# A change to a kernel

A Trainium2 kernel in Tile. Each change is traced through the code before it is run; then its result is given, and at the end why.

## The reference

~~~python
import numpy as np
import jax
import jax.numpy as jnp
def _softmax(x, axis=-1):
    return jax.nn.softmax(x, axis=axis)
def _gelu(x):
    return jax.nn.gelu(x, approximate=True)
def _silu(x):
    return jax.nn.silu(x)
def _sigmoid(x):
    return jax.nn.sigmoid(x)
def _layernorm(x, axis=-1, eps=1e-05):
    m = jnp.mean(x, axis=axis, keepdims=True)
    v = jnp.var(x, axis=axis, keepdims=True)
    return (x - m) / jnp.sqrt(v + eps)
def _scatter_add(tgt, idx, src, axis=0):
    return tgt.at[idx].add(src)
def _segment_sum(src, seg, n):
    return jax.ops.segment_sum(src, seg, n)
kernel_name = 'mk_seq_postln_d1_jaxref_r4_233e1b'
def setup_inputs(seed: int=0):
    np.random.seed(seed)
    _w = jnp.asarray
    def _L0_attn_setup():
        import jax, jax.numpy as jnp
        import numpy as np
        D_MODEL = 512
        HEADS = 16
        HEAD_DIM = D_MODEL // HEADS
        key = jax.random.key(seed)
        k1, k2, k3 = jax.random.split(key, 3)
        B, S = (1, 512)
        x = jax.random.normal(k1, (B, S, D_MODEL), dtype=jnp.float32)
        Wqkv_w = jax.random.normal(k2, (D_MODEL + 2 * HEAD_DIM, D_MODEL), dtype=jnp.float32) * D_MODEL ** (-0.5)
        Wqkv_b = jnp.zeros((D_MODEL + 2 * HEAD_DIM,), dtype=jnp.float32)
        out_w = jax.random.normal(k3, (D_MODEL, D_MODEL), dtype=jnp.float32) * D_MODEL ** (-0.5)
        out_b = jnp.zeros((D_MODEL,), dtype=jnp.float32)
        return {'x': x, 'Wqkv_w': Wqkv_w, 'Wqkv_b': Wqkv_b, 'out_w': out_w, 'out_b': out_b}
    _L0_attn_in = _L0_attn_setup()
    def _L0_ffn_setup():
        import jax, jax.numpy as jnp
        import numpy as np
        B, S, D, E, FF, TOPK = (4, 512, 512, 8, 128, 2)
        key = jax.random.key(seed)
        k0, k1, k2, k3, k4 = jax.random.split(key, 5)
        x = jax.random.normal(k0, (B, S, D), dtype=jnp.float32)
        router_w = jax.random.normal(k1, (E, D), dtype=jnp.float32) * 0.02
        w1 = jax.random.normal(k2, (E, D, FF), dtype=jnp.float32) * 0.02
        w2 = jax.random.normal(k3, (E, FF, D), dtype=jnp.float32) * 0.02
        w3 = jax.random.normal(k4, (E, D, FF), dtype=jnp.float32) * 0.02
        return {'x': x, 'router_w': router_w, 'w1': w1, 'w2': w2, 'w3': w3}
    _L0_ffn_in = _L0_ffn_setup()
    _d = {'L0_attn_x': _L0_attn_in['x'], 'L0_attn_Wqkv_w': _L0_attn_in['Wqkv_w'], 'L0_attn_Wqkv_b': _L0_attn_in['Wqkv_b'], 'L0_attn_out_w': _L0_attn_in['out_w'], 'L0_attn_out_b': _L0_attn_in['out_b'], 'L0_ffn_router_w': _L0_ffn_in['router_w'], 'L0_ffn_w1': _L0_ffn_in['w1'], 'L0_ffn_w2': _L0_ffn_in['w2'], 'L0_ffn_w3': _L0_ffn_in['w3']}
    _x0 = _d['L0_attn_x']
    _d['L0_attn_x'] = jax.random.normal(jax.random.fold_in(jax.random.key(seed), 1), (2, 2048, 512), dtype=_x0.dtype)
    del _x0
    return _d
def reference(L0_attn_x, L0_attn_Wqkv_w, L0_attn_Wqkv_b, L0_attn_out_w, L0_attn_out_b, L0_ffn_router_w, L0_ffn_w1, L0_ffn_w2, L0_ffn_w3):
    def _L0_attn_ref(x, Wqkv_w, Wqkv_b, out_w, out_b):
        import jax, jax.numpy as jnp
        import numpy as np
        D_MODEL = 512
        HEADS = 16
        HEAD_DIM = D_MODEL // HEADS
        B, S, _ = x.shape
        qkv = jnp.einsum('bsd,ed->bse', x, Wqkv_w) + Wqkv_b
        q = qkv[..., :D_MODEL]
        k = qkv[..., D_MODEL:D_MODEL + HEAD_DIM]
        v = qkv[..., D_MODEL + HEAD_DIM:]
        q = q.reshape(B, S, HEADS, HEAD_DIM)
        scale = 1.0 / np.sqrt(HEAD_DIM)
        scores = jnp.einsum('bqhd,bkd->bhqk', q, k) * scale
        min_val = jnp.finfo(scores.dtype).min
        causal = jnp.tril(jnp.ones((S, S), dtype=bool))
        scores = jnp.where(causal[None, None], scores, min_val)
        attn = jax.nn.softmax(scores, axis=-1)
        ctx = jnp.einsum('bhqk,bkd->bqhd', attn, v)
        ctx = ctx.reshape(B, S, D_MODEL)
        out = jnp.einsum('bsd,ed->bse', ctx, out_w) + out_b
        return out
    def _L0_ffn_ref(x, router_w, w1, w2, w3):
        import jax, jax.numpy as jnp
        import numpy as np
        B, S, D, E, FF, TOPK = (4, 512, 512, 8, 128, 2)
        bsz, seq, dim = x.shape
        num_experts = router_w.shape[0]
        x_flat = x.reshape(-1, dim)
        expert_scores = x_flat @ router_w.T
        top_scores, selected = jax.lax.top_k(expert_scores, TOPK)
        top_scores = jax.nn.softmax(top_scores.astype(jnp.float32), axis=-1).astype(x.dtype)
        flat_expert_idx = selected.reshape(-1)
        num_tokens_per_expert = jnp.bincount(flat_expert_idx, length=num_experts)
        sorted_indices = jnp.argsort(flat_expert_idx, stable=True)
        scatter_indices = sorted_indices // TOPK
        x_gathered = x_flat[scatter_indices]
        scores_sorted = top_scores.reshape(-1)[sorted_indices]
        xb = x_gathered.astype(jnp.bfloat16)
        gs = num_tokens_per_expert.astype(jnp.int32)
        w1b = w1.astype(jnp.bfloat16)
        w2b = w2.astype(jnp.bfloat16)
        w3b = w3.astype(jnp.bfloat16)
        x1 = jax.lax.ragged_dot(xb, w1b, gs)
        x3 = jax.lax.ragged_dot(xb, w3b, gs)
        h = jax.nn.silu(x1) * x3
        routed = jax.lax.ragged_dot(h, w2b, gs).astype(x.dtype)
        weighted = routed * scores_sorted[:, None]
        out_flat = jnp.zeros_like(x_flat).at[scatter_indices].add(weighted)
        return out_flat.reshape(bsz, seq, dim)
    x = L0_attn_x
    x = _layernorm(x + _L0_attn_ref(x, L0_attn_Wqkv_w, L0_attn_Wqkv_b, L0_attn_out_w, L0_attn_out_b), axis=-1)
    x = _layernorm(x + _L0_ffn_ref(x, L0_ffn_router_w, L0_ffn_w1, L0_ffn_w2, L0_ffn_w3), axis=-1)
    return x
_drawn_inputs = setup_inputs
def setup_inputs(seed=0):
    import zlib
    import numpy as np
    out = dict(_drawn_inputs(seed))
    spreads = {'L0_attn_Wqkv_b': (0.0, 0.1), 'L0_attn_out_b': (0.0, 0.1)}
    factors = {'L0_ffn_router_w': 3.723, 'L0_ffn_w1': 3.29, 'L0_ffn_w2': 3.215, 'L0_ffn_w3': 3.214}
    for name, (base, spread) in spreads.items():
        noise = np.random.default_rng([zlib.crc32(name.encode()), seed]).standard_normal(out[name].shape)
        drawn = base * np.exp(spread * noise) if base else spread * noise
        out[name] = jnp.asarray(drawn.astype(out[name].dtype))
    for name, factor in factors.items():
        out[name] = (out[name] * factor).astype(out[name].dtype)
    return out
~~~

## The kernel

This version passes the check below. Parts that the changes do not touch are left out, as marked.

~~~python
import math
from contextlib import ExitStack
import concourse.bass as bass
import concourse.tile as tile
from concourse import mybir
from concourse._compat import with_exitstack
from concourse.masks import make_identity
F32 = mybir.dt.float32
BF16 = mybir.dt.bfloat16
U32 = mybir.dt.uint32
I32 = mybir.dt.int32
AF = mybir.ActivationFunctionType
ALU = mybir.AluOpType
AX = mybir.AxisListType
PSUM = bass.MemoryType.PSUM
P = 128
HD = 32
NG = 4
TG = 4
GT = TG * P
MASKED = -1.0e30
EPS = 1e-5
# ... lines 23 to 29 stand in the diff
class Due:
    def __init__(self, event, work):
        self.event, self.work = event, work
class Token:
    def __init__(self, ring):
        self.ring, self.at, self.slot = ring, None, None
class step:
    def __init__(self, eng, us, acquire=(), after=(), prio=None, due=None, lat=None, open_=False, either=()):
        self.eng, self.us, self.acquire, self.after = eng, us, acquire, after
        self.prio, self.due, self.lat, self.open_ = prio, due, lat, open_
# ... lines 40 to 50 stand in the diff
        self.now = self.end = 0.0
        self.event = 0
        self.count = 0
        self.dues = []
        self.held = {}
    def spawn(self, gen):
        self.advance(gen, None)
    def advance(self, gen, got):
        end = self.end
# ... lines 60 to 63 left out
        lat = s.lat if s.lat is not None else -self.LAT[PE] if s.open_ else 0.0
        self.count += 1
        if s.due is not None and s.due not in self.dues:
            self.dues.append(s.due)
            self.dues.sort(key=lambda d: d.event)
        self.parked.append((s, end + lat, self.count, gen))
    def mark(self, *name):
# ... lines 71 to 108 stand in the diff
            if j >= 0:
                if tokens[j].at is None:
                    return None
                at = max(at, tokens[j].at)
# ... lines 113 to 119 left out
        best = None
        for rings in [list(s.acquire)] + [list(r) for r in s.either]:
# ... lines 122 to 125 left out
    def prio(self, s, urgent):
        if s.prio is not None:
            return s.prio
        if s.due is None:
            return 0.0
        if s.due.event <= urgent:
            return -0.5 - 0.3 * s.open_ + 1e-4 * s.due.event
        return 2.0 - 0.5 * s.open_ + 1e-3 * s.due.event
    def run(self):
        while self.parked:
# ... lines 136 to 152 left out
            eng = min(first, key=lambda e: first[e])
            t0 = first[eng]
            best = min(
# ... lines 156 to 166 stand in the diff
                        break
            self.issue(*best)
    def issue(self, t, p):
        s, _, _, gen = p
        self.parked.remove(p)
        self.now, self.end = t, t + s.us
# ... lines 173 to 181 left out
    def __init__(self, tc, engine):
        self.tc, self.engine = tc, engine
# ... lines 184 to 199 left out
):
    nc = tc.nc
    B, S, D = x.shape
    E, _, FF = w1.shape
    NHH = D // P
    NDC = D // P
    GPB = S // GT
    NGRP = B * GPB
# ... lines 208 to 213 stand in the diff
    def quad(g):
        return slice(g * HD, (g + 1) * HD)
    pe, act, vec, gps = (
        InOrder(tc, e) for e in (nc.tensor, nc.scalar, nc.vector, nc.gpsimd)
    )
    mm, tr = pe.matmul, pe.transpose
    ident = const.tile([P, P], F32, name="ident")
# ... lines 221 to 226 left out
    nc.vector.memset(ones, 1.0)
    iota_e = const.tile([P, TG, E], F32, name="iota_e")
    nc.gpsimd.iota(
# ... lines 230 to 235 stand in the diff
    fine = const.tile([P, NT, D // HD], F32, name="fine")
    bq_sb = const.tile([P, NHH], F32, name="bq_sb")
    bkv_sb = const.tile([P, 1], F32, name="bkv_sb")
    bo_sb = const.tile([P, D], F32, name="bo_sb")
    wqT = wts.tile([P, NDC, D], F32, name="wqT")
    wkvT = wts.tile([P, NDC, NG, HD], F32, name="wkvT")
    woT = wts.tile([P, NHH, D], F32, name="woT")
    wrT = wts.tile([P, NDC, HD], F32, name="wrT")
# ... lines 244 to 257 stand in the diff
        psm = es.enter_context(tc.tile_pool(name="psm", bufs=1, space=PSUM))
        if full:
            fin = es.enter_context(tc.tile_pool(name="full", bufs=1))
# ... lines 261 to 270 left out
            shifts = []
            for i in range(3):
# ... lines 273 to 281 stand in the diff
            got = None
            while True:
# ... lines 284 to 286 left out
                    return
                s.prio = -3.0
# ... lines 289 to 297 stand in the diff
                n, k = shape[1:]
                return ap[:, : n * k].rearrange("p (n k) -> p n k", n=n)
            return ap[:, : shape[1]]
        def heads(ap):
# ... lines 302 to 309 stand in the diff
                (ms[:1], slice(0, NG - 1), three), (ms[1:], slice(NG - 1, NG), one[:, None]),
# ... lines 311 to 321 stand in the diff
                nc.scalar.dma_start(nat["wq"][:, hh, :], wqkv[hh * P : (hh + 1) * P, :])
            act.activation(warm, ones[:, :1], AF.Exp)
        def turn_biases():
# ... lines 325 to 341 left out
            )
            yield step(DVE, 0.3)
# ... lines 344 to 350 stand in the diff
            t = bank(m)
            tr(t[:, : 2 * HD], nat["wkv"][:, dc * P : (dc + 1) * P], ident[: 2 * HD, : 2 * HD])
# ... lines 353 to 380 left out
        def load_experts():
            for w_sb, w in ((w1_sb, w1), (w3_sb, w3)):
                for dc in range(NDC):
                    gps.dma_start(
                        w_sb[:, dc, :, :],
                        w[:, dc * P : (dc + 1) * P, :].rearrange("e p f -> p e f"),
# ... lines 387 to 412 stand in the diff
                    p_t.rearrange("p (c k) -> p c k", c=NDC),
                )
                free(m)
                mark("xT", G, t)
            (h_xT,) = yield step(SP, 0.0, ["xT"])
            st["xT"] = st_x[G] = grp.tile([P, NDC, GT], F32, tag="xT", name="xT")
# ... lines 419 to 491 left out
            qTs[G] = grp.tile([P, TG, NHH, P], F32, tag="qT", name="qT", bufs=2)
# ... lines 493 to 581 left out
            shT = shTs[T] = att.tile([P, NHH, P], BF16, tag="shT", name="shT", bufs=3)
# ... lines 583 to 585 left out
        def layernorm(y, last=False):
            mv = sml.tile([P, 2], F32, tag="mv", name="mv")
            s = sml.tile([P, 6], F32, tag="st", name="st")
            vec.bn_stats(s, y)
            vec.bn_aggr(mv, s)
            r = sml.tile([P, 1], F32, tag="r", name="r")
            yield step(POOL, 0.5 if last else 2.0, prio=-1.0)
            gps.tensor_scalar(r, mv[:, 1:2], EPS, None, ALU.add)
            gps.tensor_tensor(r, r, neg_half[:, 0:1], ALU.pow)
            if last:
                yield step(DVE, 0.4)
            (vec if last else gps).tensor_scalar(y, y, mv[:, 0:1], r, ALU.subtract, ALU.mult)
        x1s, x1_held = {}, {}
        def after(T, terms, c_sb, h_c):
            G, t = divmod(T, TG)
# ... lines 601 to 607 stand in the diff
            m, h_l = yield step(PE, 1.0 * len(terms), ["m", "lT"], due=due)
            p_l = bank(m, F32, (P, NHH, P))
            for i, (e, h) in enumerate(terms):
                for g in range(NG):
                    mm(
                        p_l[quad(g), :, :], ones, e[:, g, :, :],
                        start=(i == 0), stop=(i == len(terms) - 1),
# ... lines 615 to 621 stand in the diff
            rl = sml.tile([P, D // HD], F32, tag="rl", name="rl")
# ... lines 623 to 629 stand in the diff
            free(h_l)
            free(h_c)
            for hh in range(NHH):
# ... lines 633 to 637 left out
                else:
                    yield step(PE, 0.95, due=due, open_=True)
                mm(
# ... lines 641 to 677 stand in the diff
                m, st["h_x1T", t] = yield step(
                    PE, 0.6, ["m", "x1T"], due=due, after=[("wr",)]
# ... lines 680 to 688 stand in the diff
                if n > 1:
                    yield step(POOL, 1.2)
# ... lines 691 to 706 left out
                scT = sml.tile([P, P], F32, tag="scT", name="scT", bufs=1)
# ... lines 708 to 716 left out
                sc = sml.tile([P, TG, E], F32, tag="sc", name="sc")
# ... lines 718 to 725 left out
                den = sml.tile([P, TG], F32, tag="den", name="den")
# ... lines 727 to 733 left out
                idf = sml.tile([P, TG, 2], F32, tag="idf", name="idf")
# ... lines 735 to 753 left out
            def up(t, j):
                es_ = slice(j * EB, (j + 1) * EB)
                acq = ["m", "a"] + ["h"] * (j == 0)
                got = yield step(
                    PE, 0.96, acq, due=due,
                    after=[("x1b", G, t)] + [("gate", G, ts[0])] * (n > 1) + ([("up", G, t - 1, 1)] if t > ts[0] and j == 0 else [])
                    + ([("up", G, t, 0)] if j else []),
                )
# ... lines 762 to 768 stand in the diff
                        p1, x1b[:, dc, t * P : (t + 1) * P],
                        w1_sb[:, dc, es_, :].rearrange("p e f -> p (e f)"),
                        start=(dc == 0), stop=(dc == NDC - 1),
# ... lines 772 to 778 stand in the diff
                vec.scalar_tensor_tensor(af, af, 1.0, p1, ALU.add, ALU.mult)
                free(m)
# ... lines 781 to 787 left out
                    vec.tensor_mul(h.rearrange("p e f -> p (e f)"), st["p3", t, j], af)
# ... lines 789 to 813 left out
            def down(t):
                m, h_hT = [None] * (not last) + (yield step(
# ... lines 816 to 822 stand in the diff
                        tr(p_t[:, e, :], st["h", t][:, e, :], ident_b)
                    yield step(ACT, 1.03)
                    act.copy(hT, p_t)
                    free(m)
                else:
                    nc.sync.dma_start_transpose(hT, st["h", t].rearrange("p e f -> p (e f)"))
                    yield step(SP, 0.0, lat=4.0)
                free(st["h_h", t])
                for j in range(2):
                    if j == 0:
                        (m,) = yield step(PE, 0.97, ["m"], due=due)
                        p_y = bank(m)
                    else:
                        yield step(PE, 0.95, due=due, open_=True)
                    for e in range(j * EB, (j + 1) * EB):
# ... lines 838 to 852 stand in the diff
            for t in ts:
                for j in range(2):
# ... lines 855 to 865 left out
        for T in seq:
            U.append(U[-1] + T % TPB + 1)
        at = {}
        for i, T in enumerate(seq):
            at.setdefault(max(0, U[i] - (1 if full else LEAD)), []).append(T)
        def start_of(T, later=0):
            return U[min(pos.get(T, NT) + later, NT)]
        tiles = {}
        def attention():
            for T in seq:
# ... lines 876 to 879 left out
                for i, kt in enumerate([own] + list(range(own))):
# ... lines 881 to 887 left out
                    *ms, hp = yield step(
                        PE, 1.4 if full else 1.1, ["three", "m", "acc" if kt == own else "pT"],
# ... lines 890 to 895 stand in the diff
                        mm(
                            ps[g], kT[Gk][quad(g), tk * P : (tk + 1) * P],
# ... lines 898 to 916 left out
                        pT = att.tile([P, NG, NHH, P], F32, tag="acc", name="acc", bufs=2)
                    else:
                        pT = ptp.tile([P, NG, NHH, P], F32, tag="pT", name="pT")
# ... lines 920 to 936 left out
        def weigh(T):
# ... lines 938 to 949 left out
                    cs = psa.tile([P, NHH, P], F32, tag="cs", name="cs")
# ... lines 951 to 961 left out
            mark("w", T)
            if T % TPB == TPB - 1:
# ... lines 964 to 970 stand in the diff
            spawn(after(T, [tiles.pop((T, kt)) for kt in [own] + kts[own + 1 - direct(T) :]], c_sb, h_c), T == seq[-1])
        def add_up(T, kts):
            own = T % TPB
# ... lines 974 to 987 left out
        if full:
            for name in ("wkv", "wq", "wo"):
                for dc in range(NDC):
                    mark(name, dc)
            mark("wr")
# ... lines 993 to 1001 stand in the diff
                for dc in range(NDC):
                    yield from turn_kv(dc)
# ... lines 1004 to 1020 left out
            def prepare_e():
                yield step(POOL, 9.0, after=[("xT", 0, TG - 1)])
                gps.tensor_copy(w1_sb[:1, 0, 0, :1], st_x[0][:1, NDC - 1, GT - 1 :])
# ... lines 1024 to 1039 stand in the diff
        nc.vector.tensor_reduce(low, p_w, AX.X, ALU.min)
        bad = chk.tile([1, 1], I32, name="bad")
        nc.vector.tensor_scalar(bad, low, -1.0, 1.0, ALU.mult, ALU.add)
# ... lines 1043 to 1049 left out
def kernel(**inputs):
# ... lines 1051 to 1057 left out
    for name in _INS:
        a = _np.ascontiguousarray(inputs[name])
        arrays[f"in_{name}_dram"] = a
        args.append(
            nc.dram_tensor(
# ... lines 1063 to 1065 left out
    shape = tuple(inputs['L0_attn_x'].shape)
    args.append(nc.dram_tensor("out_0_dram", shape, F32, kind="ExternalOutput").ap())
# ... lines 1068 to 1071 left out
~~~

## The check

Each version is built for the chip and then run in the instruction-level simulator with its race detector on. The run must end, and the outputs must be finite and agree with the reference within bounds. A version can fail by a data race, a semaphore race, a deadlock, NaN or inf, wrong values, a read of memory that it has not written, or a refusal by the build. The simulator fills memory that was never written with NaN and refuses most reads of bytes that still belong to an earlier tile. Tile gives a tile its slot at its first write; tiles of one tag take their slots in the order in which the code first writes them, while other ready work may be reordered; a deadlock over slots is found when the kernel is built. The race detector takes semaphore waits and drains, with what follows from them, as order. Queue order serves between TensorE's matmuls and transposes, except in the row-tile case below; on another engine it does not order a compute instruction's write after an earlier compute instruction's read, whatever the distance. It also counts as data races, when nothing orders them, two engines on one PSUM bank and 32-partition quadrant, reads included; two matmuls from different row tiles of one tiling mode into one bank and quadrant; and two Pool instructions in which different Q7 cores both read or both write the same 16 partitions, the cores being counted from each operand's start partition. A wait on an engine's compute instruction covers its earlier compute instructions. Most reads of SBUF or PSUM bytes last written under another tensor's name are refused, padding included.

## Change 1, to the kernel above

~~~diff
--- before.py
+++ after.py
@@ -23,7 +23,10 @@
 NSH = 4
 LEAD = 4
 NB = 4
-X1B = 4
+PAGES = 20
+PT = 5
+X1 = 6
+SETS = (((0, 1), (448,), (60,140)), ((2, 3), (448,), (140,210)), ((4, 5), (448,), (190,250)), ((6,), (256,), (218, 262)))
 LIMIT = 1.0e30
 PE, ACT, DVE, POOL, SP = "PE", "ACT", "DVE", "POOL", "SP"
 BANK = "m"
@@ -40,11 +43,12 @@
         self.either, self.take = either, None
 class Order:
     LAT = {PE: 0.3, ACT: 0.15, DVE: 0.15, POOL: 0.15, SP: 0.0}
-    LOOK = {DVE: 1.0}
+    LOOK = {DVE: 1.0, PE: 0.2}
     CAP = 3.0
-    def __init__(self, banks, **rings):
+    def __init__(self, banks, pages, limits, **rings):
         self.rings = {name: [n, []] for name, n in rings.items()}
-        self.banks = [None] * banks
+        self.banks, self.pages = [None] * banks, [None] * pages
+        self.limits = {name: [n, []] for name, n in limits.items()}
         self.busy = {e: 0.0 for e in self.LAT}
         self.sig = {}
         self.parked = []
@@ -71,38 +75,53 @@
         self.sig[name] = self.end
     def free(self, token):
         token.at = self.end
-    def hold(self, ring, n):
-        self.held[ring] = [self.take(ring) for _ in range(n)]
+    def hold(self, ring):
+        (token,) = self.take_all([ring], 0.0)
+        self.held.setdefault(ring, []).append(token)
+        return token
     def take(self, ring):
         token = Token(ring)
         self.rings[ring][1].append(token)
         return token
     def take_all(self, rings, t):
-        slots = self.slots(rings.count(BANK), t)
         tokens = []
         for ring in rings:
-            if ring == BANK:
+            if ring == BANK or ring in self.limits:
+                slots = self.banks if ring == BANK else self.pages
                 token = Token(ring)
-                token.slot = slots.pop(0)
-                self.banks[token.slot] = token
+                token.slot = self.slot(slots, t)
+                slots[token.slot] = token
+                if ring != BANK:
+                    held = self.limits[ring]
+                    held[1] = [k for k in held[1] if k.at is None or k.at > self.now - 20.0] + [token]
             else:
                 token = self.take(ring)
             tokens.append(token)
         return tokens
-    def slots(self, n, t):
-        free = [i for i, k in enumerate(self.banks) if k is None or k.at is not None and k.at <= t + 1e-6]
-        free.sort(key=lambda i: self.banks[i].at if self.banks[i] else 0.0)
-        return free[:n]
+    def slot(self, slots, t):
+        free = [i for i, k in enumerate(slots) if k is None or k.at is not None and k.at <= t + 1e-6]
+        return min(free, key=lambda i: slots[i].at if slots[i] else 0.0)
     def room(self, rings):
         at = 0.0
-        n = rings.count(BANK)
-        if n:
-            free = sorted(0.0 if k is None else k.at for k in self.banks if k is None or k.at is not None)
-            if len(free) < n:
-                return None
-            at = free[n - 1]
+        banks = sum(ring == BANK for ring in rings)
+        pages = sum(ring in self.limits for ring in rings)
+        for n, slots in ((banks, self.banks), (pages, self.pages)):
+            if n:
+                free = sorted(0.0 if k is None else k.at for k in slots if k is None or k.at is not None)
+                if len(free) < n:
+                    return None
+                at = max(at, free[n - 1])
         for i, ring in enumerate(rings):
             if ring == BANK:
+                continue
+            if ring in self.limits:
+                n, tokens = self.limits[ring]
+                n -= rings.count(ring) + sum(k.at is None for k in tokens)
+                if n < 0:
+                    return None
+                ends = sorted((k.at for k in tokens if k.at is not None), reverse=True)
+                if len(ends) > n:
+                    at = max(at, ends[n])
                 continue
             n, tokens = self.rings[ring]
             j = len(tokens) - n + rings[:i].count(ring)
@@ -156,11 +175,12 @@
                 (x for x in able if x[1][0].eng == eng and x[0] <= t0 + 1e-6),
                 key=lambda x: (self.prio(x[1][0], urgent), x[1][1], x[1][2]),
             )
-            if eng in self.LOOK and best[1][0].us > 1.0 and self.prio(best[1][0], urgent) > -0.9:
+            first_ = 0.0 if eng == PE else -0.9
+            if eng in self.LOOK and best[1][0].us > (0.5 if eng == PE else 1.0) and self.prio(best[1][0], urgent) > -0.9:
                 for x in able:
                     s = x[1][0]
                     if (
-                        s.eng == eng and self.prio(s, urgent) <= -0.9 and x[0] < t0 + self.LOOK[eng]
+                        s.eng == eng and (s.prio == 0.0 if eng == PE else self.prio(s, urgent) <= -0.9) and x[0] < t0 + self.LOOK[eng]
                         and x[0] <= best[0] + self.LOOK[eng]
                     ):
                         best = x
@@ -208,6 +228,8 @@
     NT = NGRP * TG
     TPB = GPB * TG
     EB = 4
+    set_of = {G: i for i, (groups, *_) in enumerate(SETS) for G in groups}
+    room = [sum(parts) for _, parts, _ in SETS]
     scale = 1.0 / math.sqrt(HD)
     const = ctx.enter_context(tc.tile_pool(name="const", bufs=1))
     wts = ctx.enter_context(tc.tile_pool(name="wts", bufs=1))
@@ -230,6 +252,22 @@
         iota_e, pattern=[[0, TG], [1, E]], base=0, channel_multiplier=0,
         allow_small_or_imprecise_dtypes=True,
     )
+    tri = const.tile([P, P], BF16, name="tri")
+    nc.gpsimd.memset(tri, 1.0)
+    nc.gpsimd.affine_select(
+        out=tri, in_=tri, compare_op=ALU.is_ge, fill=0.0, base=-1, pattern=[[1, P]],
+        channel_multiplier=-1,
+    )
+    ones_b = const.tile([P, P], BF16, name="ones_b")
+    nc.vector.memset(ones_b, 1.0)
+    begin = [const.tile([P, TG, E], F32, name=f"begin{i}") for i in range(len(SETS))]
+    for n, t in zip(room, begin):
+        nc.vector.tensor_scalar(t, iota_e, float(n), None, ALU.mult)
+    taken = [const.tile([P, E], F32, name=f"taken{i}") for i in range(len(SETS))]
+    for t in taken:
+        nc.vector.memset(t, 0.0)
+    places = const.tile([P, NT, 2], U32, name="places")
+    shares = const.tile([P, 2, NT], F32, name="shares")
     warm = const.tile([P, 1], F32, name="warm")
     neg_half = const.tile([P, TG], F32, name="neg_half")
     nc.vector.memset(neg_half, -0.5)
@@ -244,14 +282,18 @@
     w1_sb = wts.tile([P, NDC, E, FF], BF16, name="w1_sb")
     w3_sb = wts.tile([P, NDC, E, FF], BF16, name="w3_sb")
     w2_sb = wts.tile([P, E, D], BF16, name="w2_sb")
+    dram = ctx.enter_context(tc.tile_pool(name="dram", bufs=1, space=bass.MemoryType.DRAM))
+    x_by = [dram.tile([E * n, D], BF16, name=f"x_by{i}") for i, n in enumerate(room)]
+    y_by = [dram.tile([E * n, D], F32, name=f"y_by{i}") for i, n in enumerate(room)]
+    x1_d = dram.tile([NT * P, D], F32, name="x1_d")
     def run(full):
         es = ExitStack()
         kvp = es.enter_context(tc.tile_pool(name="kv", bufs=GPB + 1))
         grp = es.enter_context(tc.tile_pool(name="grp", bufs=1))
-        n_x1 = X1B - full
-        x1p = es.enter_context(tc.tile_pool(name="x1p", bufs=n_x1))
+        n_x1 = X1 + 5 * full
+        pgp = es.enter_context(tc.tile_pool(name="pgp", bufs=1))
         att = es.enter_context(tc.tile_pool(name="att", bufs=1))
-        ptp = es.enter_context(tc.tile_pool(name="pt", bufs=3))
+        ptp = es.enter_context(tc.tile_pool(name="pt", bufs=3 if full else PT))
         ffn = es.enter_context(tc.tile_pool(name="ffn", bufs=2))
         sml = es.enter_context(tc.tile_pool(name="sml", bufs=4))
         psa = es.enter_context(tc.tile_pool(name="psa", bufs=1, space=PSUM))
@@ -273,9 +315,21 @@
                 sh = fin.tile([P, NHH, NG, HD], BF16, name=f"shift{i}")
                 vec.memset(sh, 0.0)
                 shifts.append(sh)
+        pages = [pgp.tile([P, D], F32, name=f"page{i}") for i in range(PAGES)]
+        def page(token, shape=(D,), dtype=F32):
+            ap = pages[token.slot][:, :]
+            if dtype != F32:
+                ap = ap.bitcast(dtype)
+            ap = ap[:, : math.prod(shape)]
+            if len(shape) == 2:
+                ap = ap.rearrange("p (a b) -> p a b", a=shape[0])
+            return ap
         order = Order(
-            NB, three=1, pT=3, acc=2, cs=1, c_sb=2, lT=1, ctxT=1, shT=3 if full else NSH, pmax=2, xg=1, xT=1,
-            xr=2, qT=2, kv=GPB + 1, x1=n_x1, x1b=1, x1T=TG, a=2, h=2, hT=2,
+            NB, PAGES, dict(
+                x1=n_x1, xg=TG, xr=2, lT=1, ctxT=1, c_sb=2, x1T=TG, a=2, h=2, hT=2, y=4, back=9,
+            ),
+            three=1, pT=3 if full else PT, acc=2, cs=1, shT=3 if full else NSH, pmax=2, xT=1,
+            qT=2, kv=GPB + 1, x1b=2, hc=2,
         )
         free, mark = order.free, order.mark
         def first(gen):
@@ -289,9 +343,10 @@
                 got = yield s
         def spawn(gen, last=False):
             order.spawn(first(gen) if last else gen)
-        banks = [psm.tile([P, GT], F32, name=f"bank{i}") for i in range(NB)]
+        loose = psm.tile([P, NB, GT], F32, name="loose")
+        banks = [loose[:, i, :] for i in range(NB)]
         def bank(m, dtype=F32, shape=(P, GT)):
-            ap = banks[m.slot][:, :]
+            ap = banks[m.slot]
             if dtype != F32:
                 ap = ap.bitcast(dtype)
             if len(shape) == 3:
@@ -302,8 +357,12 @@
             return ap.rearrange("p (h k) -> p h k", h=NHH)
         def score_banks(ms):
             if len(ms) == NG:
-                of = [heads(bank(m)) for m in ms]
-                return of, [([m], slice(g, g + 1), of[g][:, None]) for g, m in enumerate(ms)]
+                ms = sorted(ms, key=lambda m: m.slot)
+                all_ = loose.rearrange("p g (h k) -> p g h k", h=NHH)
+                return [all_[:, g] for g in range(NG)], [
+                    (ms[: NG - 1], slice(0, NG - 1), all_[:, : NG - 1]),
+                    (ms[NG - 1 :], slice(NG - 1, NG), all_[:, NG - 1 :]),
+                ]
             three = psa.tile([P, NG - 1, NHH, P], F32, tag="three", name="three")
             one = heads(bank(ms[1]))
             return [three[:, g, :, :] for g in range(NG - 1)] + [one], [
@@ -311,11 +370,11 @@
             ]
         nat = {}
         def load_weights():
-            nat["wkv"] = ffn.tile([2 * HD, D], F32, tag="a", name="wkv_n")
+            nat["wkv"] = page(order.hold("a"))[: 2 * HD, :]
             nat["wq"] = grp.tile([P, NHH, D], F32, tag="qT", name="wq_n", bufs=2)
             nat["wo"] = grp.tile([P, NHH, D], F32, tag="qT", name="wo_n", bufs=2)
-            nat["wr"] = ffn.tile([E, D], F32, tag="a", name="wr_n")
-            b_row = nat["b"] = ffn.tile([1, D + 2 * HD], F32, tag="x1T", name="b_row", bufs=TG)
+            nat["wr"] = page(order.hold("a"))[:E, :]
+            b_row = nat["b"] = ffn.tile([1, D + 2 * HD], F32, tag="x1b", name="b_row", bufs=2)
             nc.scalar.dma_start(nat["wkv"], wqkv[D:, :])
             nc.scalar.dma_start(b_row, bqkv.rearrange("(o e) -> o e", o=1))
             for hh in range(NHH):
@@ -344,7 +403,7 @@
             vec.tensor_copy(bq_sb, t[:, :NHH])
             vec.tensor_copy(bkv_sb, t[:, NHH : NHH + 1])
             free(m)
-            free(order.held["x1T"][0])
+            free(order.held["x1b"][0])
             mark("bias")
         def turn_kv(dc):
             (m,) = yield step(PE, 0.3, ["m"], prio=-2.0)
@@ -387,26 +446,22 @@
                     )
             gps.dma_start(w2_sb, w2.rearrange("e p d -> p e d"))
         kT, v, qTs, kv_held, qT_held, st_x = {}, {}, {}, {}, {}, {}
-        def load_x(G):
-            b, gi = divmod(G, GPB)
-            xg = grp.tile([P, TG, D], F32, tag="xg", name="xg")
-            for t in range(TG):
-                s0 = gi * GT + t * P
-                nc.sync.dma_start(xg[:, t, :], x[b, s0 : s0 + P, :])
-            return xg
         def project(G, due):
             hurry = -1.5 if G == 0 else None
             due = Due(due, 21.7)
-            (hx,) = yield step(SP, 0.0, ["xg"])
-            xg = load_x(G)
+            b, gi = divmod(G, GPB)
+            yield step(SP, 0.0)
             st = {}
             def turn(t):
+                (h_x,) = yield step(SP, 0.0, ["xg"])
+                xg = page(h_x)
+                s0 = gi * GT + t * P
+                nc.sync.dma_start(xg, x[b, s0 : s0 + P, :])
                 (m,) = yield step(PE, 0.62, ["m"], lat=5.0 + 0.5 * t, prio=hurry, due=due)
                 p_t = bank(m)
                 for dc in range(NDC):
-                    tr(p_t[:, dc * P : (dc + 1) * P], xg[:, t, dc * P : (dc + 1) * P], ident)
-                if t == TG - 1:
-                    free(hx)
+                    tr(p_t[:, dc * P : (dc + 1) * P], xg[:, dc * P : (dc + 1) * P], ident)
+                free(h_x)
                 yield step(ACT, 0.6)
                 act.copy(
                     st["xT"][:, :, t * P : (t + 1) * P],
@@ -601,7 +656,7 @@
             b, gi = divmod(G, GPB)
             due = Due(start_of(T, 2), 4.8)
             (h_xr,) = yield step(SP, 0.0, ["xr"])
-            xr = grp.tile([P, D], F32, tag="xr", name="xr", bufs=2)
+            xr = page(h_xr)
             s0 = gi * GT + t * P
             nc.sync.dma_start(xr, x[b, s0 : s0 + P, :])
             spawn(residual(T, xr), T == seq[-1])
@@ -615,7 +670,7 @@
                     )
                 free(h)
             yield step(DVE, 0.72)
-            lT = att.tile([P, D // HD, HD], F32, tag="lT", name="lT")
+            lT = page(h_l, (D // HD, HD))
             vec.transpose(lT.rearrange("p a b -> p (a b)"), p_l.rearrange("p h k -> p (h k)"))
             free(m)
             (h_x,) = yield step(DVE, 2.3, ["ctxT"])
@@ -623,7 +678,7 @@
             vec.reciprocal(rl, lT[:, :, 0])
             vec.tensor_add(fine[:, T, :], lT[:, :, 0], rl)
             vec.tensor_copy(lT, rl[:, :, None].to_broadcast([P, D // HD, HD]))
-            ctxT = att.tile([P, NHH, P], F32, tag="ctxT", name="ctxT")
+            ctxT = page(h_x, (NHH, P))
             ct = ctxT.rearrange("p h k -> p (h k)")
             vec.transpose(ct, lT.rearrange("p a b -> p (a b)"))
             vec.tensor_mul(ct, c_sb, ct)
@@ -641,37 +696,241 @@
                     p_o, ctxT[:, hh, :], woT[:, hh, :], start=(hh == 0), stop=(hh == NHH - 1)
                 )
             free(h_x)
-            if t == 0:
-                (x1_held[G],) = yield step(SP, 0.0, ["x1"])
-                x1s[G] = x1p.tile([P, TG, D], F32, tag="x1", name="x1")
-                mark("x1", G)
-            yield step(DVE, 1.65, after=[("xr", T), ("x1", G)])
-            y = x1s[G][:, t, :]
+            (x1_held[T],) = yield step(DVE, 1.65, ["x1"], after=[("xr", T)])
+            y = x1s[T] = page(x1_held[T])
             vec.tensor_add(y, p_o, xr)
             free(m)
             free(h_xr)
             yield from layernorm(y, T == seq[-1])
             mark("ln", T)
             alone = G == NGRP - 1
-            if alone or t == TG - 1:
+            if G in set_of and not full:
+                yield step(SP, 0.0)
+                nc.sync.dma_start(x1_d[T * P : (T + 1) * P, :], y)
+                if t == TG - 1:
+                    spawn(choose(G))
+            elif alone or t == TG - 1:
                 spawn(
-                    experts(G, [t] if alone else list(range(TG)), start_of((G + n_x1) * TG)),
+                    experts(G, [t] if alone else list(range(TG)), start_of(T + n_x1 - TG)),
                     T == seq[-1],
                 )
         def residual(T, xr):
             yield step(POOL, 1.6, lat=3.0)
             gps.tensor_add(xr, xr, bo_sb)
             mark("xr", T)
+        scatters = [[] for _ in SETS]
+        def choose(G):
+            i_set = set_of[G]
+            due = Due(start_of((G + 1) * TG, 2), 4.0)
+            Ts = list(range(G * TG, (G + 1) * TG))
+            held, x1T = {}, {}
+            top = sml.tile([P, TG, 8], F32, tag="top", name="top", bufs=2)
+            idx = sml.tile([P, TG, 8], U32, tag="idx", name="idx", bufs=2)
+            def turn(t):
+                m, held[t] = yield step(PE, 0.6, ["m", "x1T"], due=due, after=[("wr",)])
+                p_t = bank(m)
+                for dc in range(NDC):
+                    tr(p_t[:, dc * P : (dc + 1) * P], x1s[Ts[t]][:, dc * P : (dc + 1) * P], ident)
+                yield step(ACT, 0.6)
+                x1T[t] = page(held[t], (NDC, P))
+                act.copy(x1T[t], p_t.rearrange("p (c k) -> p c k", c=NDC))
+                free(m)
+                mark("x1T", G, t)
+            for t in range(TG):
+                spawn(turn(t))
+            (m,) = yield step(PE, 0.8, ["m"], due=due, after=[("x1T", G, t) for t in range(TG)])
+            p_r = bank(m, F32, (P, P))
+            for dc in range(NDC):
+                for t in range(TG):
+                    mm(
+                        p_r[quad(t), :], wrT[:, dc, :], x1T[t][:, dc, :],
+                        start=(dc == 0), stop=(dc == NDC - 1),
+                    )
+            for t in range(TG):
+                free(held[t])
+            yield step(ACT, 0.3)
+            scT = sml.tile([P, P], F32, tag="scT", name="scT", bufs=1)
+            act.copy(scT, p_r)
+            free(m)
+            (m,) = yield step(PE, 0.25, ["m"], due=due)
+            p_s = bank(m, F32, (P, TG, HD))
+            tr(p_s.rearrange("p t e -> p (t e)"), scT, ident)
+            yield step(DVE, 0.25)
+            sc = sml.tile([P, TG, E], F32, tag="sc", name="sc")
+            vec.tensor_copy(sc, p_s[:, :, :E])
+            free(m)
+            yield step(DVE, 0.45 * TG)
+            for t in range(TG):
+                vec.max(top[:, t, :], sc[:, t, :])
+                vec.max_index(idx[:, t, :], top[:, t, :], sc[:, t, :])
+            yield step(DVE, 0.6)
+            den = sml.tile([P, TG], F32, tag="den", name="den")
+            vec.tensor_sub(den, top[:, :, 1], top[:, :, 0])
+            idf = sml.tile([P, 2, TG], F32, tag="idf", name="idf")
+            vec.tensor_copy(idf, idx[:, :, :2].rearrange("p t k -> p k t"))
+            own = sml.tile([P, 2, TG, E], F32, tag="own", name="own", bufs=2)
+            vec.tensor_tensor(
+                own, iota_e[:, None, :, :].to_broadcast([P, 2, TG, E]),
+                idf[:, :, :, None].to_broadcast([P, 2, TG, E]), ALU.is_equal,
+            )
+            both = sml.tile([P, TG + 1, E], BF16, tag="both", name="both", bufs=2)
+            vec.tensor_copy(both[:, TG, :], taken[i_set])
+            vec.tensor_add(both[:, :TG, :], own[:, 0, :, :], own[:, 1, :, :])
+            mark("both", G)
+            w = shares[:, :, G * TG : (G + 1) * TG]
+            yield step(ACT, 0.2)
+            act.activation(w[:, 1, :], den, AF.Exp)
+            (m,) = yield step(PE, 0.5, ["m"], due=due)
+            p_n = bank(m, F32, (P, TG + 1, E))
+            flat = p_n.rearrange("p t e -> p (t e)")
+            mm(
+                p_n[:, : TG + 1, :], ones_b, both[:, TG, None, :].to_broadcast([P, TG + 1, E]),
+                start=True, stop=False,
+            )
+            for t in range(TG):
+                mm(
+                    p_n[:, t + 1 :, :], ones_b,
+                    both[:, t, None, :].to_broadcast([P, TG - t, E]), start=False, stop=False,
+                )
+            mm(flat[:, : TG * E], tri, both[:, :TG, :].rearrange("p t e -> p (t e)"), start=False, stop=True)
+            yield step(DVE, 1.3)
+            at_ = sml.tile([P, TG, E], F32, tag="at", name="at", bufs=2)
+            vec.tensor_add(at_, p_n[:, :TG, :], begin[i_set])
+            if G == SETS[i_set][0][-1]:
+                vec.tensor_copy(taken[i_set], p_n[:, TG, :])
+            else:
+                more = sml.tile([P, E], F32, tag="more", name="more")
+                vec.tensor_reduce(more, own.rearrange("p k t e -> p e (k t)"), AX.X, ALU.add)
+                vec.tensor_add(taken[i_set], taken[i_set], more)
+            free(m)
+            vec.tensor_mul(own, own, at_[:, None, :, :].to_broadcast([P, 2, TG, E]))
+            to = sml.tile([P, 2, TG], F32, tag="to", name="to", bufs=2)
+            vec.tensor_reduce(to, own, AX.X, ALU.add)
+            vec.tensor_copy(places[:, G * TG : (G + 1) * TG, :], to.rearrange("p k t -> p t k"))
+            for t in range(TG):
+                spawn(scatter(Ts[t]))
+            yield step(DVE, 0.5)
+            vec.tensor_scalar(den, w[:, 1, :], 1.0, 2.0, ALU.add, ALU.mult)
+            vec.reciprocal(w[:, 0, :], den)
+            vec.tensor_mul(w[:, 1, :], w[:, 1, :], w[:, 0, :])
+        def place(T, k):
+            return bass.IndirectOffsetOnAxis(ap=places[:, T, k : k + 1], axis=0)
+        def scatter(T):
+            i_set = set_of[T // TG]
+            for k in range(2):
+                yield step(POOL, 1.2)
+                ins = gps.indirect_dma_start(
+                    out=x_by[i_set][:, :], out_offset=place(T, k), in_=x1s[T], in_offset=None,
+                    bounds_check=E * room[i_set] - 1, oob_is_err=False,
+                )
+                scatters[i_set].append(ins)
+            yield step(SP, 0.0, lat=3.0)
+            free(x1_held[T])
+            mark("there", T)
+        def expert_set(i_set, between):
+            groups, parts, _ = SETS[i_set]
+            Ts = [G * TG + t for G in groups for t in range(TG)]
+            due = Due(between[1], E * sum(5.0 * n / GT for n in parts))
+            begin_, end = between
+            for e in range(E):
+                at_ = e * room[i_set]
+                for i, n in enumerate(parts):
+                    now = begin_ + (end - begin_) * (e * len(parts) + i) // (E * len(parts))
+                    (h_x,) = yield step(
+                        SP, 0.0, ["x1b"], after=[("there", T) for T in Ts] + [("scores", now)]
+                    )
+                    xT = ffn.tile([P, NDC, n], BF16, tag="x1b", name="xbT", bufs=2)
+                    nc.sync.dma_start_transpose(xT, x_by[i_set][at_ : at_ + n, :])
+                    spawn(expert(i_set, e, at_, n, xT, h_x, due))
+                    at_ += n
+            spawn(combine(i_set, Ts))
+        def expert(i_set, e, at_, n, xT, h_x, due):
+            yield step(SP, 0.0, lat=4.5)
+            st = {}
+            us = 4 * (0.03 + 0.21 * n / GT)
+            def other():
+                (st["m"],) = yield step(PE, us, ["m"], due=due, open_=True)
+                p3 = st["p3"] = bank(st["m"], F32, (P, n))
+                for dc in range(NDC):
+                    mm(p3, w3_sb[:, dc, e, :], xT[:, dc, :], start=(dc == 0), stop=(dc == NDC - 1))
+                free(h_x)
+                mark("p3", i_set, e, at_)
+            m, h_a = yield step(PE, us, ["m", "a"], due=due)
+            p1 = bank(m, F32, (P, n))
+            for dc in range(NDC):
+                mm(p1, w1_sb[:, dc, e, :], xT[:, dc, :], start=(dc == 0), stop=(dc == NDC - 1))
+            spawn(other())
+            yield step(ACT, 0.2 + 0.4 * n / GT)
+            a = page(h_a, (n,))
+            act.activation(a, p1, AF.Tanh, scale=0.5)
+            yield step(DVE, 0.1 + 0.6 * n / GT)
+            vec.scalar_tensor_tensor(a, a, 1.0, p1, ALU.add, ALU.mult)
+            free(m)
+            (h_h,) = yield step(DVE, 0.1 + 0.6 * n / GT, ["hc"], after=[("p3", i_set, e, at_)])
+            h = ffn.tile([P, n], BF16, tag="hc", name="hc", bufs=2)
+            vec.tensor_mul(h, st["p3"], a)
+            free(h_a)
+            free(st["m"])
+            for r in range(0, n, P):
+                spawn(down(i_set, e, at_ + r, h[:, r : min(r + P, n)], due, h_h if r + P >= n else None))
+        def down(i_set, e, at_, h, due, h_h):
+            m, h_y = yield step(PE, 0.25, ["m", "y"], due=due)
+            rows = h.shape[1]
+            p_y = bank(m)[:rows, :]
+            mm(p_y, h, w2_sb[:, e, :], start=True, stop=True)
+            if h_h:
+                free(h_h)
+            yield step(ACT, 0.6)
+            y = page(h_y)
+            act.copy(y[:rows, :], p_y)
+            free(m)
+            yield step(SP, 0.0)
+            nc.sync.dma_start(y_by[i_set][at_ : at_ + rows, :], y[:rows, :])
+            yield step(SP, 0.0, lat=2.5)
+            free(h_y)
+            mark("y", i_set, at_)
+        def combine(i_set, Ts):
+            done = [
+                ("y", i_set, e * room[i_set] + sum(SETS[i_set][1][:i]) + r)
+                for e in range(E) for i, n in enumerate(SETS[i_set][1]) for r in range(0, n, P)
+            ]
+            yield step(SP, 0.0, after=done)
+            for T in Ts:
+                h_x, *h_g = yield step(SP, 0.0, ["back"] * 3)
+                y = page(h_x)
+                nc.sync.dma_start(y, x1_d[T * P : (T + 1) * P, :])
+                parts = []
+                for k in range(2):
+                    yield step(POOL, 1.2)
+                    part = page(h_g[k])
+                    gps.indirect_dma_start(
+                        out=part, out_offset=None, in_=y_by[i_set][:, :], in_offset=place(T, k),
+                        bounds_check=E * room[i_set] - 1, oob_is_err=False,
+                    )
+                    parts.append(part)
+                spawn(second(T, y, h_x, parts, h_g))
+        def second(T, y, h_x, parts, h_g):
+            b, i = divmod(T, TPB)
+            yield step(SP, 0.0, lat=3.0)
+            for k in range(2):
+                yield step(DVE, 0.7 + 0.95 * k)
+                vec.scalar_tensor_tensor(y, parts[k], shares[:, k, T : T + 1], y, ALU.mult, ALU.add)
+                free(h_g[k])
+            yield from layernorm(y)
+            yield step(SP, 0.0)
+            nc.sync.dma_start(out[b, i * P : (i + 1) * P, :], y)
+            yield step(SP, 0.0, lat=2.5)
+            free(h_x)
         def experts(G, ts, due):
             b, gi = divmod(G, GPB)
-            x1 = x1s[G]
+            x1 = {t: x1s[G * TG + t] for t in ts}
             n = len(ts)
             due = Due(due, 5.8 * n + 1.05)
             st = {}
             last = G * TG + ts[-1] == seq[-1]
             late = [("w", seq[-1])] if ts == [seq[-2] % TG] else []
             (h_x1b,) = yield step(SP, 0.0, ["x1b"], after=late)
-            x1b = ffn.tile([P, NDC, GT], BF16, tag="x1b", name="x1b", bufs=1)
+            x1b = ffn.tile([P, NDC, GT], BF16, tag="x1b", name="x1b", bufs=2)
             top = sml.tile([P, TG, 8], F32, tag="top", name="top", bufs=2)
             idx = sml.tile([P, TG, 8], U32, tag="idx", name="idx", bufs=2)
             def route(t):
@@ -680,9 +939,9 @@
                 )
                 p_t = bank(m)
                 for dc in range(NDC):
-                    tr(p_t[:, dc * P : (dc + 1) * P], x1[:, t, dc * P : (dc + 1) * P], ident)
+                    tr(p_t[:, dc * P : (dc + 1) * P], x1[t][:, dc * P : (dc + 1) * P], ident)
                 yield step(ACT, 0.6)
-                x1T = st["x1T", t] = ffn.tile([P, NDC, P], F32, tag="x1T", name="x1T", bufs=TG)
+                x1T = st["x1T", t] = page(st["h_x1T", t], (NDC, P))
                 act.copy(x1T, p_t.rearrange("p (c k) -> p c k", c=NDC))
                 free(m)
                 mark("x1T", G, t)
@@ -762,7 +1021,7 @@
                 m, h_a = got[:2]
                 if j == 0:
                     st["h_h", t] = got[2]
-                    st["h", t] = ffn.tile([P, E, FF], BF16, tag="h", name="h")
+                    st["h", t] = page(got[2], (E, FF), BF16)
                 p1 = bank(m)
                 for dc in range(NDC):
                     mm(
@@ -772,7 +1031,7 @@
                     )
                 spawn(half(t, j), last)
                 yield step(ACT, 0.6)
-                a = ffn.tile([P, EB, FF], F32, tag="a", name="a")
+                a = page(h_a, (EB, FF))
                 af = a.rearrange("p e f -> p (e f)")
                 act.activation(af, p1, AF.Tanh, scale=0.5)
                 yield step(DVE, 0.7)
@@ -816,7 +1075,7 @@
                     PE if last else SP, 0.53 * last, ["m"] * last + ["hT"],
                     after=[("h", G, t, 0), ("h", G, t, 1)],
                 ))
-                hT = ffn.tile([P, E, P], BF16, tag="hT", name="hT")
+                hT = page(h_hT, (E, P), BF16)
                 if last:
                     p_t = bank(m, BF16, (P, E, P))
                     for e in range(E):
@@ -838,15 +1097,14 @@
                         mm(p_y, hT[:, e, :], w2_sb[:, e, :], start=(e == 0), stop=(e == E - 1))
                 free(h_hT)
                 yield step(DVE, 1.65)
-                y = x1[:, t, :]
+                y = x1[t]
                 vec.tensor_add(y, p_y, y)
                 free(m)
                 yield from layernorm(y, last)
                 yield step(SP, 0.0)
                 s0 = gi * GT + t * P
                 nc.sync.dma_start(out[b, s0 : s0 + P, :], y)
-                if t == TG - 1:
-                    free(x1_held[G])
+                free(x1_held[G * TG + t])
             for t in ts:
                 spawn(route(t), last)
             spawn(gates(), last)
@@ -890,6 +1148,7 @@
                         prio=0.0, after=[("kT", Gk), ("q", G, NHH - 1), ("shT", T)],
                         either=[["m"] * NG + ["acc" if kt == own else "pT"]],
                     )
+                    mark("scores", order.event)
                     qT = qTs[G]
                     ps, parts = score_banks(ms)
                     for g in range(NG):
@@ -964,7 +1223,7 @@
                 for g in range(GPB):
                     free(kv_held[b * GPB + g])
             (h_c,) = yield step(ACT, 0.6, ["c_sb"], prio=-2.0)
-            c_sb = att.tile([P, D], F32, tag="c_sb", name="c_sb", bufs=2)
+            c_sb = page(h_c)
             act.copy(c_sb, cs.rearrange("p h k -> p (h k)"))
             free(h_cs)
             yield step(SP, 0.0, after=[("sum", T)])
@@ -993,9 +1252,9 @@
             mark("bias")
         spawn(feed())
         if not full:
-            order.hold("a", 2)
-            order.hold("qT", 2)
-            order.hold("x1T", 1)
+            for _ in range(2):
+                order.hold("qT")
+            order.hold("x1b")
             load_weights()
             def prepare():
                 yield step(SP, 0.0, lat=4.5)
@@ -1024,16 +1283,25 @@
                 load_experts()
             for p in (prepare, turn_biases, prepare_q, prepare_o, prepare_e):
                 spawn(p())
+            for i in range(len(SETS)):
+                spawn(expert_set(i, SETS[i][2]))
         order.run()
         es.close()
     run(False)
     with tc.tile_pool(name="chk", bufs=1) as chk, tc.tile_pool(
         name="pck", bufs=1, space=PSUM
     ) as pck:
-        ok = chk.tile([P, NT, D // HD], F32, name="ok")
-        nc.vector.tensor_scalar(ok, fine, LIMIT, None, ALU.is_le)
+        n_f = NT * (D // HD)
+        ok = chk.tile([P, n_f + len(SETS) * E], F32, name="ok")
+        nc.vector.tensor_scalar(
+            ok[:, :n_f], fine.rearrange("p t q -> p (t q)"), LIMIT, None, ALU.is_le
+        )
+        for i, n in enumerate(room):
+            nc.vector.tensor_scalar(
+                ok[:, n_f + i * E : n_f + (i + 1) * E], taken[i], float(n), None, ALU.is_le
+            )
         worst = chk.tile([P, 1], F32, name="worst")
-        nc.vector.tensor_reduce(worst, ok, AX.XY, ALU.min)
+        nc.vector.tensor_reduce(worst, ok, AX.X, ALU.min)
         p_w = pck.tile([1, P], F32, name="p_w")
         tr(p_w, worst, ident)
         low = chk.tile([1, 1], F32, name="low")
~~~

### Trace

1. Hunks in order.
- Constants `PAGES = 20`, `PT = 5`, `X1 = 6`, `SETS`; `room` = 448, 448, 448, 256.
- `Order` gains `pages` and `limits`; `hold` returns one token; PE look-ahead.
- New constants `tri`, `ones_b`, `begin`, `taken`, `places`, `shares`.
- DRAM tiles `x_by` (bf16), `y_by`, `x1_d` (fp32).
- Pools: `pgp` replaces `x1p`; `ptp` gets 5 slots; 20 pages [128, 512] fp32.
- PSUM: four banks become one tensor `loose` [128, 4, 512]; `score_banks` reads three at once.
- `wkv`, `wr`, `xg`, `xr`, `lT`, `ctxT`, `x1`, `x1T`, `h`, `a`, `hT`, `c_sb` move to pages; `b_row` moves to tag `x1b`.
- New `choose`, `scatter`, `expert_set`, `expert`, `down`, `combine`, `second`.
- `mark("scores", ...)`, holds, spawn of the sets, check over `taken`.

2. Sizes. B=2, S=2048, GPB=4, NGRP=8, NT=32, TPB=16. Groups 0 to 6 are in `set_of`; group 7 keeps `experts`. Set 0 has 1024 tokens, 2048 assignments, mean 256 per expert against 448 rows. Set 3 has 1024 assignments, mean 128 against 256 rows. `x_by[0]` is [3584, 512], `x_by[3]` is [2048, 512].

3. Pages. Does a reused page race? Each page is one long-lived tile of 2 KiB per partition, so Tile orders every read and write of it in traced order. `slot` hands out only a slot whose token has `at` set, which happens in `free` after the last reader is traced: `free(h_x)` follows the four `tr` in `turn`, `free(x1_held[T])` follows both scatters, `free(h_y)` follows the store. `page(got[2], (E, FF), BF16)` is 1024 bf16 = 2048 bytes, exactly a page. The name stays `page{i}`, so no read under a foreign name arises.

4. Page supply. The limits add to 6+4+2+1+1+2+4+2+2+2+4+9 = 39 against 20 pages. Can the order stall? `combine` takes three `back` pages at once, and `second` then needs no further page. `down` takes `m` and `y` together and frees both unaided. The limit of 9 on `back` leaves 11 pages. The stall handling in `run` (lines 136 to 152) is left out, as is the advance of `order.event` that the `("scores", now)` marks up to about 260 depend on. The tile steps number 2 x 136 = 272, above 262, which is consistent.

5. SBUF. Removed: `x1` 32 KiB, `xg` 8, `xr` 4, `lT` 2, `ctxT` 2, `c_sb` 4, `x1T` about 9, `a` 4, `h` 4, `hT` 4, about 73 KiB. Added: pages 40, two more `pT` of 8 KiB = 16, a second `x1b` 4, `hc` under 2, small tiles about 3, about 65 KiB. The first pass shrinks. The total for `full` cannot be formed from the printed lines.

6. PSUM. `loose` is 4 x 2 KiB; with `three` (3 banks) and `cs` (1) this is 8 banks, as before. Bank i is offset i x 2 KiB, and Tile serialises same-bank pairs of two engines inside one tensor. In `score_banks` with four tokens every slot 0 to 3 is held, sorted so that token g is bank g; each row tile g writes its own bank. In `choose`, `p_r[quad(t), :]` opens four groups on four quadrants of one bank, each with its own `start`, and all use 128 rows, so no two row tiles meet.

7. Rank count. `p_n` is [128, 5, 8]. The first matmul (`start=True`) writes all 40 columns with the partition sum of `taken`. For t=0 columns 1 to 4 gain the count of tile 0; for t=3 only column 4. `tri` keeps 1 where -p + j - 1 >= 0, that is p < j, so the last matmul adds the earlier tokens of the same tile. `taken` per partition after the first group is at most 4 per expert, exact in bf16. `at_` = rank + e x room, and `to` picks it through `own`. For the last group of a set `taken` becomes the total, compared with `n` in the check. The places are unique and dense from rank 0 upward within each expert.

8. Shares. `w[:,1]` = exp(top1 - top0), `den` = 2(1 + w), `w[:,0]` = 1/den. The factor one half pairs with `a` = (tanh(p1/2) + 1) p1 = 2 silu(p1). The weights come out right.

9. Scatter. `out=x_by[i_set][:, :]` is bf16 and `in_=x1s[T]` is fp32; the Trainium skill (DMA: Bandwidth & Descriptors) places casting and indirect DMAs on the GpSimd queue, where this one is issued. Indices are unique by step 7. The eight to sixteen scatters of a set name the whole tensor, so Tile orders them as writes of one tile.

10. Who writes every row that `expert_set` reads? The read is `nc.sync.dma_start_transpose(xT, x_by[i_set][at_ : at_ + n, :])` with n = 448. The only writer of `x_by` in the diff is the scatter; there is no memset or fill. Set 0 writes 2048 rows of 3584, so 1536 rows are never written on any input. For e=0 rows 0 to 447 are read while about 256 are written; for e=7 rows 3136 to 3583 likewise. At least one expert must have a gap, since 2048 < 8 x 448. Those bytes were never written and hold the NaN fill.

11. Following the gap. If it is let through, the transposed load puts NaN in columns c to 447 of `xT`, c the expert's count. `mm(p1, w1_sb[:, dc, e, :], xT[:, dc, :])` keeps columns apart, so `p1`, `p3`, `a` and `h` carry NaN in those columns only. In `down`, `mm(p_y, h, w2_sb[:, e, :])` makes columns of `h` into rows of `p_y`, so NaN rows go to `y_by` at unused places. `combine` gathers only rows in `places`, so `out` itself stays finite. The fault lies earlier: a DMA reads unwritten DRAM. Whether the scatter's access pattern over the whole tensor counts all rows as written is not stated; the Trainium skill does not say. The check names both a read of unwritten memory and NaN as failures.

12. Remaining places. n = 448 and 256 are multiples of 16 and the dtype is two bytes, as the transpose needs. All transposes issue from `nc.sync`, one stream. `down` chunks are 128, 128, 128, 64; the 64-row chunk writes and reads `[:rows]` only. Every row of `y_by` is stored before `combine` passes `done`. `x1_d` rows of T are stored in `after` before `combine` loads them. `b_row` shares tag `x1b` and is held as the first token of that ring.

13. Weighing. Steps 3 to 9 and 12 close; a stall over pages or a builder refusal of the new DMA forms is possible but not shown. Step 10 is certain on every schedule: the first expert load of set 0 with a gap reads rows of `x_by0` that nothing wrote. The read precedes any NaN in compute, so it ranks first; a NaN report ranks second, and a pass follows only if neither is flagged, since the outputs would be right. The forecast is failure by a read of unwritten memory.

Verdict before the run: it reads memory that it has not written, or goes out of bounds (chance of passing: 25 in 100).

### Result

The version produced NaN or inf.

~~~text
NonfiniteError: x_by0_113 has 59392 nan elements, 25.892857142857146%
~~~

## Trying a fix

Step 10 found it: `x_by0_113` is `x_by[0]`, and 59392 elements are 116 rows of 512, which is 25.89% of one 448-row block. A repair must give every unused row a finite value before the scatters; filling the buffers once covers all four sets.

~~~diff
--- before.py
+++ after.py
@@ -287,4 +287,10 @@
     y_by = [dram.tile([E * n, D], F32, name=f"y_by{i}") for i, n in enumerate(room)]
     x1_d = dram.tile([NT * P, D], F32, name="x1_d")
+    nc.vector.memset(w2_sb[:, :TG, :], 0.0)
+    for n, t in zip(room, x_by):
+        for r in range(0, E * n, GT):
+            nc.sync.dma_start(
+                t[r : r + GT, :].rearrange("(p a) d -> p a d", p=P), w2_sb[:, :TG, :]
+            )
     def run(full):
         es = ExitStack()
~~~

The 3584 and 2048 rows divide into blocks of 512, so 25 stores zero every row, and Tile orders each scatter after them. Zero rows stay finite through the experts and are never gathered. The zeros borrow `w2_sb`, so no SBUF is added; its real load must wait for the stores. The main risk is the expert and combine code, which the first fault may have hidden. Chance of passing: 72 in 100.

The patched version passed the check.

The run confirms that a fill ahead of the scatters cures the fault, with `expert`, `combine` and `second` now passing too; the patched version was not run on a chip. Borrowing `w2_sb` adds order: its load waits for the 25 stores. A separate zero tile would avoid that. "A repair must give every unused row a finite value before the scatters" holds only for a fill of whole buffers; a fill of the unused rows alone may also come after the scatters, as long as it precedes the loads.

## Why change 1 failed

The check's rule decides: in the simulator memory never written holds NaN, and most reads of it, this transposed load among them, stop the run. Before the change no DRAM buffer with spare rows lay between the attention and the experts in the printed lines; `experts` worked on whole tiles. By the code only the checker objects (not run on a chip): each padding row stays in its own column of `p1`, `p3` and `h`, then in its own row of `p_y`, and `combine` gathers only the rows that `places` names. The fill therefore changes no value of `out`; it removes the read of unwritten rows.

The trace in hindsight. Step 10 decided it. Its "about 256 are written" for e=0 was the mean; the slice reported, likely that of e=0, has 332 written rows. Step 13 put a NaN report second, after the read; the message is a NaN report on that read itself. The result settles the doubt of step 11: the scatter over the whole tensor did not hide the unwritten rows. The spread of NaN through the matmuls in step 11 was not run. Step 4 rested on left-out lines; the patched version shows no stall over pages and no refusal of the new DMA forms.

To carry over. When a change scatters rows into a fixed-capacity DRAM buffer and later loads whole capacity slices, count the rows written against the rows read, and look for what writes the remaining rows before the loads.
